# Setup-phase load order and buffering for the embedding and QKV weights, with part of the weight write-back moved into the main phase

A Trainium2 kernel in raw Bass, reviewed for correctness before it was run.

## The reference

~~~python
import numpy as np
import jax
import jax.numpy as jnp
def _softmax(x, axis=-1):
    return jax.nn.softmax(x, axis=axis)
def _gelu(x):
    return jax.nn.gelu(x, approximate=True)
def _silu(x):
    return jax.nn.silu(x)
def _sigmoid(x):
    return jax.nn.sigmoid(x)
def _layernorm(x, axis=-1, eps=1e-05):
    m = jnp.mean(x, axis=axis, keepdims=True)
    v = jnp.var(x, axis=axis, keepdims=True)
    return (x - m) / jnp.sqrt(v + eps)
def _scatter_add(tgt, idx, src, axis=0):
    return tgt.at[idx].add(src)
def _segment_sum(src, seg, n):
    return jax.ops.segment_sum(src, seg, n)
kernel_name = 'mk_cond_resid_d2_seqx_r2_08221c'
def setup_inputs(seed: int=0):
    np.random.seed(seed)
    _w = jnp.asarray
    def _rec_inputs():
        import jax
        import jax.numpy as jnp
        _rk = jax.random.key(seed)
        x = -0.0003929 + 0.9999 * jax.random.normal(jax.random.fold_in(_rk, 1), (4, 1024, 1024), jnp.float32)
        _lenS = 1024 - jax.random.randint(jax.random.fold_in(_rk, 7), (4,), 0, max(1, 1024 // 4) + 1, jnp.int32)
        _lenS2 = 1024 - jax.random.randint(jax.random.fold_in(_rk, 8), (4,), 0, max(1, 1024 // 4) + 1, jnp.int32)
        cond_2048 = 0.00782532 + 1.00527 * jax.random.normal(jax.random.fold_in(_rk, 11), (4, 1024), jnp.float32)
        return (x, cond_2048)
    x, cond_2048 = _rec_inputs()
    def _L0_cond_setup():
        import jax, jax.numpy as jnp
        import numpy as np
        HEADS = 16
        EPS = 1e-06
        def _rms_norm(x, g):
            xf = x.astype(jnp.float32)
            y = xf * jax.lax.rsqrt(jnp.mean(xf * xf, axis=-1, keepdims=True) + EPS)
            return y.astype(x.dtype) * g
        key = jax.random.key(seed)
        ks = jax.random.split(key, 6)
        b, n, dim, emb_dim = (4, 1024, 1024, 1024)
        d_head = dim // HEADS
        return {'x': jax.random.normal(ks[0], (b, n, dim), jnp.float32), 'emb': jax.random.normal(ks[1], (b, 1, emb_dim), jnp.float32), 'W_emb': jax.random.normal(ks[2], (emb_dim, 2 * dim), jnp.float32) * emb_dim ** (-0.5), 'b_emb': jnp.zeros((2 * dim,), jnp.float32), 'g_norm': jnp.ones((dim,), jnp.float32), 'W_qkv': jax.random.normal(ks[3], (dim, 3 * dim), jnp.float32) * dim ** (-0.5), 'g_q': jnp.ones((d_head,), jnp.float32), 'g_k': jnp.ones((d_head,), jnp.float32), 'W_out': jax.random.normal(ks[4], (dim, dim), jnp.float32) * dim ** (-0.5)}
    _L0_cond_all = _L0_cond_setup()
    _L0_cond_in = {k: v for k, v in _L0_cond_all.items() if k in ('W_emb', 'b_emb', 'g_norm', 'W_qkv', 'g_q', 'g_k', 'W_out')}
    del _L0_cond_all
    def _L1_cond_setup():
        import jax, jax.numpy as jnp
        import numpy as np
        key = jax.random.key(seed)
        k1, k2, k3 = jax.random.split(key, 3)
        B, L, D, K = (4, 2048, 1024, 4)
        x = jax.random.normal(k1, (B, L, D), dtype=jnp.float32)
        w = jax.random.normal(k2, (K, 1, D), dtype=jnp.float32) * 0.1
        b = jax.random.normal(k3, (D,), dtype=jnp.float32) * 0.1
        return {'x': x, 'w': w, 'b': b}
    _L1_cond_all = _L1_cond_setup()
    _L1_cond_in = {k: v for k, v in _L1_cond_all.items() if k in ('b',)}
    del _L1_cond_all
    return {'x': x, 'cond_2048': cond_2048, 'L0_cond_W_emb': _L0_cond_in['W_emb'], 'L0_cond_b_emb': _L0_cond_in['b_emb'], 'L0_cond_g_norm': _L0_cond_in['g_norm'], 'L0_cond_W_qkv': _L0_cond_in['W_qkv'], 'L0_cond_g_q': _L0_cond_in['g_q'], 'L0_cond_g_k': _L0_cond_in['g_k'], 'L0_cond_W_out': _L0_cond_in['W_out'], 'L1_cond_b': _L1_cond_in['b']}
def reference(x, cond_2048, L0_cond_W_emb, L0_cond_b_emb, L0_cond_g_norm, L0_cond_W_qkv, L0_cond_g_q, L0_cond_g_k, L0_cond_W_out, L1_cond_b):
    import jax
    import jax.numpy as jnp
    def _L0_cond_ref(x, emb, W_emb, b_emb, g_norm, W_qkv, g_q, g_k, W_out):
        import jax, jax.numpy as jnp
        import numpy as np
        HEADS = 16
        EPS = 1e-06
        def _rms_norm(x, g):
            xf = x.astype(jnp.float32)
            y = xf * jax.lax.rsqrt(jnp.mean(xf * xf, axis=-1, keepdims=True) + EPS)
            return y.astype(x.dtype) * g
        b, n, dim = x.shape
        h = HEADS
        d = dim // h
        scale_shift = emb @ W_emb + b_emb
        scale, shift = jnp.split(scale_shift, 2, axis=-1)
        xn = _rms_norm(x, g_norm) * (1.0 + scale) + shift
        qkv = xn @ W_qkv
        qkv = qkv.reshape(b, n, 3, h, d)
        q, k, v = jnp.moveaxis(qkv, 2, 0)
        q = jnp.swapaxes(q, 1, 2)
        k = jnp.swapaxes(k, 1, 2)
        v = jnp.swapaxes(v, 1, 2)
        q = _rms_norm(q, g_q)
        k = _rms_norm(k, g_k)
        logits = jnp.einsum('bhqd,bhkd->bhqk', q, k) * d ** (-0.5)
        attn = jax.nn.softmax(logits, axis=-1)
        o = jnp.einsum('bhqk,bhkd->bhqd', attn, v)
        o = jnp.swapaxes(o, 1, 2).reshape(b, n, dim)
        return o + o @ W_out
    def _L1_cond_ref(x, w, b):
        import jax, jax.numpy as jnp
        import numpy as np
        K = w.shape[0]
        D = x.shape[-1]
        y = jax.lax.conv_general_dilated(x, w, window_strides=(1,), padding=[(K - 1, 0)], feature_group_count=D, dimension_numbers=('NWC', 'WIO', 'NWC'))
        return y + b
    x = x + _L0_cond_ref(x, cond_2048[:, None, :], L0_cond_W_emb, L0_cond_b_emb, L0_cond_g_norm, L0_cond_W_qkv, L0_cond_g_q, L0_cond_g_k, L0_cond_W_out)
    x = x + _L1_cond_ref(x, cond_2048[:, None, :], L1_cond_b)
    return x
_drawn_inputs = setup_inputs
def setup_inputs(seed=0):
    import zlib
    import numpy as np
    out = dict(_drawn_inputs(seed))
    spreads = {'L0_cond_b_emb': (0.0, 0.1),
     'L0_cond_g_norm': (1.0, 0.578),
     'L0_cond_g_q': (1.0, 0.6),
     'L0_cond_g_k': (1.0, 0.6)}
    factors = {}
    for name, (base, spread) in spreads.items():
        noise = np.random.default_rng([zlib.crc32(name.encode()), seed]).standard_normal(out[name].shape)
        drawn = base * np.exp(spread * noise) if base else spread * noise
        out[name] = jnp.asarray(drawn.astype(out[name].dtype))
    for name, factor in factors.items():
        out[name] = (out[name] * factor).astype(out[name].dtype)
    return out
~~~

## The kernel before

This version passed the check below.

Parts that the change does not touch are left out, as marked.

~~~python
from contextlib import ExitStack
import numpy as np
import concourse.bass as bass
from concourse import mybir
P = 128
F32 = mybir.dt.float32
F16 = mybir.dt.float16
U32 = mybir.dt.uint32
I32 = mybir.dt.int32
ALU = mybir.AluOpType
ACT = mybir.ActivationFunctionType
AX = mybir.AxisListType
RMAX = bass.bass_isa.ReduceOp.max
EPS = 1e-6
DH = 64
LAG = 4
X_UP = 256.0
W_UP = 1024.0
QKV_DOWN = 2.0 ** -16
QK_UP = 64.0
P_SHIFT = 12 * float(np.log(2.0))
EXPONENT = 0x7F800000
TINY = 1e-30
NORM_UP = 32.0
# ... lines 25 to 28 left out
def dims(x, W_qkv):
    B, N, D = x.shape
    K = D // P
    assert N == D and K == 8 and B == 4 and W_qkv.shape == (D, 3 * D)
    return B, N, D, K
FRONT = 4
LATE = 24600
def late_chunk(late, c, K):
    size = K * 2 * 6 * DH
    return late[:, (c - FRONT) * size:(c - FRONT + 1) * size].rearrange("p (h s n) -> p h s n", h=K, s=2)
def wo_chunk(wo, c, K):
    size = K * 2 * 6 * DH
    flat = wo.rearrange("p c s n -> p (c s n)")
    return flat[:, (c - 1) * size:c * size].rearrange("p (h s n) -> p h s n", h=K, s=2)
def bass_cond_attention_conv(nc, x, cond, W_emb, b_emb, g_norm, W_qkv, g_q, g_k, W_out, b_conv, out):
    B, N, D, K = dims(x, W_qkv)
    U = B * K
    with ExitStack() as ctx:
        def sb(name, shape, dt):
            return ctx.enter_context(nc.sbuf_tensor(name, shape, dt))
        def sem(name):
            return ctx.enter_context(nc.semaphore(name))
        const = dict(
            eye32=sb("eye32", [P, P], F32), eye16=sb("eye16", [P, P], F16),
            wo=sb("wo", [P, K, 2, D], F16),
            eps_u=sb("eps_u", [P, U], F32),
            back=sb("back", [P, U], F32),
# ... lines 56 to 63 left out
        )
        shared = dict(
            w_sb=sb("w_sb", [P, K, 2, 6 * DH], F16),
            pT=sb("pT", [P, 8, 2 * K, P], F16),
            late=sb("late", [P, LATE], F16),
            rows=sb("rows", [P, 2, D], F32),
            x_rs=sb("x_rs", [P, K], F32),
            mod_rows=sb("mod_rows", [B * 2 * K, P], F32),
            w0_in=sem("w0_in"), wo_out=sem("wo_out"),
            late_out=[sem(f"late_out{i}") for i in range(2)],
        )
        w_dram = nc.dram_tensor("w_dram", [K, P, K, 2, 6 * DH], F16, kind="Internal").ap()
        xn_dram = nc.dram_tensor("xn_dram", [U - K, P, K * 2 * P], F16, kind="Internal").ap()
        o_dram = nc.dram_tensor("o_dram", [B * (K // 2) * K, P, 4 * P], F16, kind="Internal").ap()
        mod_dram = nc.dram_tensor("mod_dram", [B, 2, K, P], F32, kind="Internal").ap()
        prepare(nc, const, shared, w_dram, x, cond, W_emb, b_emb, g_norm, W_qkv, g_q, g_k, b_conv)
        main(nc, const, shared, w_dram, mod_dram, xn_dram, o_dram, x, W_qkv, W_out, out)
def prepare(nc, const, shared, w_dram, x, cond, W_emb, b_emb, g_norm, W_qkv, g_q, g_k, b_conv):
    B, N, D, K = dims(x, W_qkv)
    rows = B * K + 4 * K
    row_embb, row_g, row_cb = B * K, B * K + 2 * K, B * K + 3 * K
    w0_in, wo_out, late_out, wo = shared["w0_in"], shared["wo_out"], shared["late_out"], const["wo"]
    with ExitStack() as ctx:
        def sb(name, shape, dt):
            return ctx.enter_context(nc.sbuf_tensor(name, shape, dt))
        def psum(name, shape, dt):
            return ctx.enter_context(nc.psum_tensor(name, shape, dt))
        def sem(name):
            return ctx.enter_context(nc.semaphore(name))
        emb_w = sb("emb_w", [P, 2, 2 * D], F32)
        wq_raw = sb("wq_raw", [P, 4, 3 * D], F32)
        wq_pair = sb("wq_pair", [P, 2, K, 2, 6 * DH], F16)
        wq_inv = sb("wq_inv", [P, K], F32)
        ps_mod = psum("ps_mod", [P, 2 * D], F32)
        ps_e = psum("ps_e", [P, 2 * D], F32)
        two, up = const["mod_two"], const["mod_up"]
        x_rs = shared["x_rs"]
        flat = wo[:].rearrange("p c s n -> p (c s n)")
        dump = flat[:, 2 * K * 12 * DH:2 * K * 12 * DH + 3 * D]
        spare = flat[:, 2 * K * 12 * DH + 3 * D:2 * K * D].bitcast(F32)
        small = spare[0:rows, 0:P]
# ... lines 105 to 109 left out
        wide = spare[:, 448:512].rearrange("p (b i k) -> p b i k", b=B, i=2)
        wq_max = tiny[:, 0:K]
        wq_two = tiny[:, 8:8 + K]
        wq_ss = tiny[:, 16:16 + K]
        x_ss = tiny[:, 24:24 + K]
        top = tiny[:, 32:32 + B]
        topr = tiny[:, 36:36 + B]
        gmax = tiny[:, 40:44]
        twoi = tiny[:, 44:44 + B]
        erow = emb_w[0:B, 0, :]
        small_in = sem("small_in")
        g_in = sem("g_in")
        emb_in = [sem(f"emb_in{i}") for i in range(2)]
        wq_in = [sem(f"wq_in{i}") for i in range(4)]
        x_in = [sem(f"x_in{i}") for i in range(2)]
        wq_out = sem("wq_out")
        eye = sem("eye")
        eyed = sem("eyed")
        small_t = sem("small_t")
        small_c = sem("small_c")
        emb_mm = sem("emb_mm")
        emb_row = sem("emb_row")
        emb_t = sem("emb_t")
# ... lines 133 to 143 left out
        wq_hi = sem("wq_hi")
        wq_lo = sem("wq_lo")
        top_in = sem("top_in")
        top_all = sem("top_all")
        x_sq = sem("x_sq")
        x_ms = sem("x_ms")
        emb_v = W_emb.rearrange("(c p) n -> c p n", p=P)
        wq_v = W_qkv.rearrange("(c p) n -> c p n", p=P)
        x_t = x.rearrange("b n d -> (b n) d")
        first_x = [shared["pT"][:, i].rearrange("p c n -> p (c n)").bitcast(F32) for i in range(K)]
        block = ctx.enter_context(nc.Block())
        by_sums = (1, 3, 5)
        def pair_of(c):
            if c in (0, 3):
                return wq_pair[:, c // 3]
            return wo_chunk(wo[:], c, K) if c < FRONT else late_chunk(shared["late"], c, K)
        def by_head(c, s, j):
            return pair_of(c)[:, :, s, :].rearrange("p g (h j d) -> p g h j d", h=2, j=3)[:, :, :, j, :]
        def raw_by_head(c, j):
            return wq_raw[:, c % 4, j * D:(j + 1) * D].rearrange("p (g h d) -> p g h d", h=2, d=DH)
        @block.sync
        def _(sp):
            def load_wq(c):
                need(sp, wq_lo, c - 3)
                sp.dma_start(wq_raw[:, c % 4, :], wq_v[c]).then_inc(wq_in[c % 4], 16)
            def load_x(v):
                sp.dma_start(first_x[v], x_t[v * P:(v + 1) * P, :]).then_inc(x_in[v // 4], 16)
            def first_w(c):
                sp.wait_ge(wq_lo, c + 1)
                sp.dma_start(shared["w_sb"][:, c].rearrange("p s n -> p (s n)"),
                             pair_of(c)[:, 0].rearrange("p s n -> p (s n)")).then_inc(w0_in, 16)
            def keep_wq(c, done):
                sp.dma_start(w_dram[:, :, c].rearrange("h p s n -> p h (s n)"),
                             pair_of(c).rearrange("p h s n -> p h (s n)")).then_inc(done, 16)
            sp.dma_start(small[0:B * K, :], cond.rearrange("b (c p) -> (b c) p", p=P)).then_inc(small_in, 16)
            sp.dma_start(small[row_embb:row_g, :], b_emb.rearrange("(c p) -> c p", p=P)).then_inc(small_in, 16)
            sp.dma_start(small[row_g:row_cb, :], g_norm.rearrange("(c p) -> c p", p=P)).then_inc(small_in, 16)
            sp.dma_start(small[row_cb:rows, :], b_conv.rearrange("(c p) -> c p", p=P)).then_inc(small_in, 16)
            load_wq(0)
            sp.dma_start(gq[:, 0, :], g_q.rearrange("(a d) -> a d", a=1).to_broadcast([P, DH])).then_inc(g_in, 16)
            sp.dma_start(gq[:, 1, :], g_k.rearrange("(a d) -> a d", a=1).to_broadcast([P, DH])).then_inc(g_in, 16)
            for c in range(1, 4):
                load_wq(c)
            for c in range(4, K):
                load_wq(c)
                first_w(c - 4)
            for v in range(K):
                load_x(v)
            keep_wq(0, wq_out)
            keep_wq(3, wq_out)
            first_w(4)
            keep_wq(4, late_out[0])
            first_w(5)
            keep_wq(5, late_out[0])
            first_w(6)
            keep_wq(1, wo_out)
            first_w(7)
            sp.wait_ge(wq_out, 32)
        @block.gpsimd
        def _(pool):
            nc.gpsimd.memset(const["eye32"][:], 0.0).then_inc(eye, 1)
            nc.gpsimd.memset(const["power"][:], -0.5)
            nc.gpsimd.memset(const["carry"][:], 1.0).then_inc(eye, 1)
            pool.wait_ge(eye, 2)
            nc.gpsimd.affine_select(out=const["eye32"][:], in_=const["eye32"][:], compare_op=ALU.not_equal,
# ... lines 209 to 212 left out
            for i, c in enumerate(by_sums):
                pool.wait_ge(wq_sq, i + 1)
                nc.gpsimd.tensor_scalar(wq_ss[:, c:c + 1], wq_ss[:, c:c + 1], TINY, None, ALU.max).then_inc(wq_floor, 1)
                pool.wait_ge(wq_floor, i + 1)
                nc.gpsimd.tensor_tensor(wq_max[:, c:c + 1], wq_ss[:, c:c + 1], const["power"][:, 0:1],
                                        ALU.pow).then_inc(wq_pw, 1)
            pool.wait_ge(top_in, 1)
            nc.gpsimd.partition_all_reduce(topr[:], top[:], P, RMAX).then_inc(top_all, 1)
            pool.wait_ge(x_ms, 1)
            nc.gpsimd.tensor_tensor(x_rs[:, 0:4], x_rs[:, 0:4], const["power"][:, 0:4], ALU.pow)
        @block.scalar
        def _(act):
            def load_emb(c):
                need(act, emb_mm, c - 1)
                nc.scalar.dma_start(emb_w[:, c % 2, :], emb_v[c]).then_inc(emb_in[c % 2], 16)
            def high(c):
                act.wait_ge(wq_scaled, c + 1)
                for j in range(3):
                    nc.scalar.activation(by_head(c, 0, j), raw_by_head(c, j), ACT.Copy,
                                         scale=wq_inv[:, c:c + 1]).then_inc(wq_hi, 1)
            def wq_squares(c):
                act.wait_ge(wq_in[c % 4], 16 * (c // 4 + 1))
                need(act, wq_sq, by_sums.index(c))
                nc.scalar.activation(dump[:], wq_raw[:, c % 4, :], ACT.Square,
                                     accum_out=wq_ss[:, c:c + 1]).then_inc(wq_sq, 1)
            def x_square(v):
                act.wait_ge(x_in[v // 4], 64)
                act.wait_ge(wq_sq, len(by_sums))
                need(act, x_sq, v)
                nc.scalar.activation(dump[:, 0:D], first_x[v], ACT.Square, accum_out=x_ss[:, v:v + 1]).then_inc(x_sq, 1)
            def read_rows(k0, k1, first):
                for i in range(2):
                    act.wait_ge(mod_bc, first + i + 1)
                    nc.scalar.activation(shared["rows"][:, i, k0 * P:k1 * P],
                                         ps_mod[:, i * D + k0 * P:i * D + k1 * P], ACT.Copy).then_inc(mod_cp, 1)
            for c in range(3):
                load_emb(c)
            high(0)
            load_emb(3)
            wq_squares(1)
            load_emb(4)
            high(1)
            load_emb(5)
            high(2)
            load_emb(6)
            wq_squares(3)
            load_emb(7)
            high(3)
            high(4)
            wq_squares(5)
            high(5)
            act.wait_ge(emb_mm, K)
            nc.scalar.activation(erow, ps_e[0:B, :], ACT.Copy).then_inc(emb_row, 1)
            high(6)
            for v in range(4):
                x_square(v)
            read_rows(0, K - 1, 0)
            for v in range(4, 6):
                x_square(v)
            high(7)
            read_rows(K - 1, K, 2)
            for v in range(6, K):
                x_square(v)
        @block.tensor
        def _(pe):
            pe.wait_ge(small_in, 64)
            pe.wait_ge(eyed, 1)
            nc.tensor.transpose(ps_mod[:, 0:rows], small[:], const["eye32"][0:rows, 0:rows]).then_inc(small_t, 1)
            pe.wait_ge(small_c, 1)
            cT = smallT[:, 0:B * K].rearrange("p (b c) -> p c b", c=K)
            for c in range(K):
                pe.wait_ge(emb_in[c % 2], 16 * (c // 2 + 1))
                for n in range(4):
                    last = nc.tensor.matmul(ps_e[0:B, n * 512:(n + 1) * 512], cT[:, c, :],
                                            emb_w[:, c % 2, n * 512:(n + 1) * 512], start=(c == 0), stop=(c == K - 1))
                last.then_inc(emb_mm, 1)
            pe.wait_ge(emb_row, 1)
            for m in range(2 * K):
                last = nc.tensor.transpose(ps_e[:, m * B:(m + 1) * B], erow[:, m * P:(m + 1) * P],
                                           const["eye32"][0:B, 0:B])
            last.then_inc(emb_t, 1)
            def broadcast(k0, k1):
                for i in range(2):
                    for k in range(k0, k1):
# ... lines 297 to 309 left out
        def _(v):
            steps = [0]
            def step(ins):
                steps[0] += 1
                ins.then_inc(dve, 1)
                v.wait_ge(dve, steps[0])
            def power_of_two(out, in_):
                step(nc.vector.tensor_scalar(in_, in_, TINY, None, ALU.max))
                step(nc.vector.tensor_scalar(out.bitcast(U32), in_.bitcast(U32), EXPONENT, None, ALU.bitwise_and))
            def scale_by_maximum(c):
                v.wait_ge(wq_in[c % 4], 16 * (c // 4 + 1))
                step(nc.vector.tensor_reduce(wq_max[:, c:c + 1], wq_raw[:, c % 4, :], axis=AX.X, op=ALU.max,
                                             apply_absolute_value=True))
                power_of_two(wq_two[:, c:c + 1], wq_max[:, c:c + 1])
                step(nc.vector.reciprocal(wq_inv[:, c:c + 1], wq_two[:, c:c + 1]))
                nc.vector.tensor_scalar(wq_inv[:, c:c + 1], wq_inv[:, c:c + 1], W_UP, None,
                                        ALU.mult).then_inc(wq_scaled, 1)
            def scale_by_sums(c):
                v.wait_ge(wq_pw, by_sums.index(c) + 1)
                step(nc.vector.tensor_scalar(wq_inv[:, c:c + 1].bitcast(U32), wq_max[:, c:c + 1].bitcast(U32),
                                             EXPONENT, None, ALU.bitwise_and))
                step(nc.vector.reciprocal(wq_two[:, c:c + 1], wq_inv[:, c:c + 1]))
# ... lines 332 to 334 left out
            def lows_of(c, parts=range(3)):
# ... lines 336 to 343 left out
                if j == 2:
                    last.then_inc(wq_lo, 1)
            def weigh(k0, k1):
                for i in range(2):
# ... lines 348 to 368 left out
            step(nc.vector.tensor_tensor(const["g_qk"][:], gq[:, 0, :], gq[:, 1, :], ALU.mult))
            step(nc.vector.tensor_reduce(gmax[:, 0:1], const["g_qk"][:], axis=AX.X, op=ALU.max,
                                         apply_absolute_value=True))
            power_of_two(gmax[:, 1:2], gmax[:, 0:1])
# ... lines 373 to 399 left out
            for b in range(B):
                step(nc.vector.tensor_reduce(top[:, b:b + 1], mod[:, :, :, b], axis=AX.XY, op=ALU.max,
                                             apply_absolute_value=True))
            nc.vector.memset(gmax[:, 3:4], 1.0).then_inc(top_in, 1)
# ... lines 404 to 416 left out
            v.wait_ge(mod_t, 1)
            nc.vector.tensor_copy(shared["mod_rows"][:], ps_e[0:B * 2 * K, 512:512 + P]).then_inc(mod_c, 1)
def main(nc, const, shared, w_dram, mod_dram, xn_dram, o_dram, x, W_qkv, W_out, out):
    B, N, D, K = dims(x, W_qkv)
    U = B * K
    NS = 2 * K
    HN = N // 2
    KH = K // 2
    NG = K // 2
    QG = 2 * P
    TAPS = B
    H = TAPS - 1
    INV_UP = 2.0 ** 22
    x_t = x.rearrange("b n d -> (b n) d")
    out_t = out.rearrange("b n d -> (b n) d")
    wo_v = W_out.rearrange("(c p) n -> c p n", p=P)
    w_sb, pT, rows, late = (shared[name] for name in ("w_sb", "pT", "rows", "late"))
    w0_in, late_out, wo_out = shared["w0_in"], shared["late_out"], shared["wo_out"]
    with ExitStack() as ctx:
        def sb(name, shape, dt):
            return ctx.enter_context(nc.sbuf_tensor(name, shape, dt))
        def psum(name, shape, dt):
            return ctx.enter_context(nc.psum_tensor(name, shape, dt))
        def sem(name):
            return ctx.enter_context(nc.semaphore(name))
# ... lines 442 to 466 left out
        y_tmp = sb("y_tmp", [P, B], F32)
        stack = late[:, 0:8192].rearrange("p (a j n) -> p a j n", a=2, j=4)
        prob = late[:, 8192:12288].bitcast(F32).rearrange("p (h n) -> p h n", h=2)
        oT_in = late[:, 12288:16384].rearrange("p (c s n) -> p c s n", c=K, s=2)
        xr = late[:, 16384:18432].bitcast(F32).rearrange("p (a n) -> p a n", a=2)
        acc = late[:, 18432:20480].bitcast(F32).rearrange("p (m n) -> p m n", m=4)
        pairT = late[:, 20480:22528].rearrange("p (c n) -> p c n", n=P)
        yT = late[:, 22528:24600].bitcast(F32).rearrange("p (m n) -> p m n", m=4)
        scores = psum("scores", [P, 2, N], F32)
        values = psum("values", [P, 512], F32)
# ... lines 477 to 587 left out
        last_oT = [xn_sb[:, 2 * i:2 * i + 2].rearrange("p a c n -> p (a c n)").rearrange(
            "p (c s n) -> p c s n", c=K, s=2) for i in range(NG)]
        wo_slots = const["wo"][:].rearrange("p c s n -> p (c s n)").bitcast(F32).rearrange("p (c n) -> p c n", c=K)
        wo_raw = [wo_slots[:, c + 1] for c in range(K - 1)] + [xr.rearrange("p a n -> p (a n)")]
        w_f32 = w_sb[:].rearrange("p c s n -> p (c s n)").bitcast(F32)
# ... lines 593 to 626 left out
        def _(sp):
            def passed():
                sp.sem_inc(gate, 1)
            def load_rows(b):
                need(sp, x_mod, K * b)
                sp.wait_ge(mod_out, 16)
                sp.dma_start(rows[:].rearrange("p i n -> p (i n)"),
                             mod_dram[b].rearrange("(a i) k p -> a (i k p)", a=1).to_broadcast([P, 2 * D])
                             ).then_inc(rows_in, 16)
            def load_x(v):
                need(sp, x_lo, v)
                passed()
# ... lines 639 to 658 left out
            def load_w(w, i):
# ... lines 660 to 662 left out
                sp.dma_start(w_sb[:, cs].rearrange("p c s n -> p (c s n)"),
                             w_dram[bass.ds(w % K, 1), :, cs].rearrange("a p c s n -> (a p) (c s n)")
                             ).then_inc(w_in[i], 16)
            def load_wo(c):
                if c == 0:
                    sp.wait_ge(wo_out, 32)
                    sp.wait_ge(w1_in, 16 * (K - 1))
                if c == K - 1:
                    sp.wait_ge(late_out[1], 32)
                sp.dma_start(wo_raw[c], wo_v[c]).then_inc(wo_in[c // 2], 16)
            def load_xn(b, t):
# ... lines 674 to 689 left out
            def load_oT(T):
                need(sp, op_mm, 2 * T)
                if T == 0:
                    sp.wait_ge(late_out[1], 32)
                passed()
                sp.wait_ge(o_st, 16 * (NG * (T + K - 1) + 2))
# ... lines 696 to 718 left out
            def load_last_xr(i):
                T = U - K - 1 + i
# ... lines 721 to 725 left out
                    sp.wait_ge(xn_in[K - 1], 16 * B)
                elif i == 4:
                    sp.wait_ge(h_ss, 2 * U)
                    sp.wait_ge(x_lo, U)
                elif i < 8:
                    sp.wait_ge(qkv_mm, K * U)
                else:
                    sp.wait_ge(op_mm, 2 * (U - K - 1))
                sp.dma_start(last_xr[i], x_block(T, T % 2)).then_inc(last_xr_ld[i], 16)
            def unit(u, par, qkv, xs, outs, fins):
                w, v, T = u + 1, u + K, u - K
                more = qkv and not (static(u) and u + 2 >= U)
                batch_ends = static(u) and u // K + 1 < B
                direct = batch_ends and u % K == K - 1
                begun = not (static(u) and u == 0)
                last = u + 1 == U
                for p in range(K):
                    for h in range(2):
                        if p:
                            transpose_p(u, 2 * p - 2 + h)
                        elif begun:
                            transpose_p(u - 1, NS - 2 + h)
                    if u + 2 == U and p == 7:
                        load_last_xr(0)
                    if last:
                        for i in ((1,), (), (2,), (), (), (), (), ())[p]:
                            load_last_xr(i)
                    if u == 0:
                        load_wo(p)
                    if p == 0 and outs and par == 0:
                        load_oT(T)
                    if p == 1:
                        if begun:
                            store_o(u - 1, 2)
                        if outs and not last:
                            load_xr(T, par)
                    if p == 2:
                        if xs and direct:
                            transpose_x(v, pair, xn_sb[:, K - 1], xn_in[K - 1])
                        elif xs:
                            if u == 0:
                                sp.wait_ge(late_out[1], 32)
                            if begun:
                                sp.wait_ge(x_st, 16 * u)
# ... lines 770 to 790 left out
                    if p == 6:
                        if xs and not (static(u) and v + 1 >= U):
                            load_x(v + 1)
                        if more and not gives_early(u):
                            load_w(w + 1, 2)
# ... lines 796 to 800 left out
                    if batch_ends and u % K >= K - 2:
                        for t in (((), (), (0,), (1,), (2,), (), (3,), ()),
                                  ((4,), (5,), (6,), (), (), (), (), ()))[u % K - (K - 2)][p]:
                            load_xn(u // K + 1, t)
            sp.dma_start(mod_dram.rearrange("b i k p -> (b i k) p"), shared["mod_rows"][:]).then_inc(mod_out, 16)
            def second_w(first, last, source):
                sp.dma_start(w_sb[:, first:last], source).then_inc(w1_in, 16)
            for v in range(K):
                transpose_x(v, first_pair[v % 4], xn_sb[:, v], xn_in[v])
            sp.wait_ge(qkv_mm, K)
            second_w(0, 1, w_dram[1, :, 0:1])
            second_w(1, 2, wo_chunk(const["wo"], 1, K)[:, 1:2])
            second_w(2, 3, wo_chunk(const["wo"], 2, K)[:, 1:2])
            second_w(3, 4, w_dram[1, :, 3:4])
            sp.wait_ge(late_out[0], 32)
            second_w(4, 6, w_dram[1, :, 4:6])
            for c in (6, 7):
                second_w(c, c + 1, late_chunk(late, c, K)[:, 1:2])
            load_x(K)
            sp.dma_start(w_dram[:, :, 2].rearrange("h p s n -> p h (s n)"),
                         wo_chunk(const["wo"], 2, K).rearrange("p h s n -> p h (s n)")).then_inc(wo_out, 16)
            for c in (7, 6):
                sp.dma_start(w_dram[:, :, c].rearrange("h p s n -> p h (s n)"),
                             late_chunk(late, c, K).rearrange("p h s n -> p h (s n)")).then_inc(late_out[1], 16)
            in_units(unit, sp, load_rows)
            for h in range(2):
                transpose_p(U - 1, NS - 2 + h)
            for g in range(1, NG):
                load_last_oT(g)
                load_last_xr(2 * g + 1)
                load_last_xr(2 * g + 2)
            for T in range(U - K - 1, U):
                for hh in range(2):
# ... lines 834 to 838 left out
        def _(pe):
# ... lines 840 to 885 left out
            def project(w, t, q0, q1, fins=None):
# ... lines 887 to 897 left out
                for c in range(2 * q0, 2 * q1):
                    if t == 0 and w == 0 and c == 0:
                        pe.wait_ge(w0_in, 16 * K)
                    elif t == 0 and w == 1 and c == 0:
                        pe.wait_ge(w1_in, 16 * (K - 1))
# ... lines 903 to 919 left out
            def out_product(T, par, hh, i, oT_, xr_, free, c0=0, c1=K):
# ... lines 921 to 926 left out
                for c in range(c0, c1):
                    for a, b in ((0, 0), (0, 1), (1, 0)):
                        nc.tensor.matmul(dst, const["wo"][:, c, b, m * P:(m + 1) * P], oT_[:, c, a, :],
                                         start=(c == 0 and a == b == 0 and c1 == K), stop=False)
                if c1 < K:
# ... lines 932 to 956 left out
            def tail_product(i, hh, c0=0):
# ... lines 958 to 960 left out
                for m in range(2):
                    out_product(T, i % 2, hh, m, last_oT[g], last_xr[i + 1], free if m == 0 else (), c0)
            def keep_clock(count):
                for _ in range(count):
                    nc.tensor.matmul(proj[:, 0, :], const["eye16"][:], const["eye16"][:, 0:1].to_broadcast([P, 512]),
                                     start=True, stop=True)
            def unit(u, par, qkv, xs, outs, fins):
# ... lines 968 to 970 left out
                for p in range(K):
                    if gives_early(u) and p == 7:
                        project(w + 1, 0, 0, 4)
                    elif qkv and not outs and p == 7:
                        pe.wait_ge(qkv_ev, K * w + 7)
                        keep_clock(12)
                    score(u, p, par)
                    if p % 2 == 0 and p >= 4:
# ... lines 979 to 985 left out
                    if qkv and p == 7:
                        if gives_early(u):
                            project(w + 1, 1, 0, 4)
                        elif not outs:
                            keep_clock(8)
                        stacks(w, 1, 1, misc[:], (h_ev, 3 * w + 1))
                        stacks(w, 1, 0, proj[:, 0, :], (y_ev, 2 * T + 1) if outs else
# ... lines 993 to 1019 left out
                    if fins and p == 4:
                        out_transposes(T - 1, 1, (f_ev, 2 * T - 1))
                    if p % 2 == 1 and p >= 3:
                        attend(u, (p - 3) // 2, par, 0)
                    elif p == 1 and begun:
                        attend(u - 1, 3, 1 - par, 0)
                    if qkv and not outs and p == 5:
                        stacks(w, 0, 0, misc[:], (qkv_ev, 0))
                        stacks(w, 0, 1, proj[:, 1, :], (qkv_ev, K * w + 8))
            keep_clock(26)
            for t in range(K):
                project(0, t, 0, 4)
            stacks(0, 0, 0, misc[:], (qkv_ev, 0))
            stacks(0, 0, 1, proj[:, 1, :], (qkv_ev, K))
            pe.wait_ge(qkv_ev, K - 1)
            keep_clock(14)
            stacks(0, 1, 1, misc[:], (h_ev, 1))
            stacks(0, 1, 0, proj[:, 0, :], (qkv_ev, K - 1))
            in_units(unit, pe)
# ... lines 1039 to 1049 left out
            for i in range(2, K):
                T = U - K + i
# ... lines 1052 to 1059 left out
        def _(act):
            def exponent(u, p, h, par):
# ... lines 1062 to 1066 left out
                nc.scalar.activation(prob[:, h, :], scores[:, h, :], ACT.Exp, bias=bias[:, s:s + 1],
                                     scale=const["l_scale"][:, 0:1],
                                     accum_out=total[:, par * NS + s:par * NS + s + 1]).then_inc(exp_done, 1)
            def high(u, p, h):
                s = 2 * p + h
                act.wait_ge(exp_done, slot(u, s) + 1)
# ... lines 1073 to 1083 left out
            def squares(w, hf, free):
# ... lines 1085 to 1087 left out
                nc.scalar.activation(square[:].rearrange("p (t n) -> p t n", n=2 * DH),
                                     stage[:, hf, :, 0:2 * DH], ACT.Square).then_inc(h_sq, 1)
            def high_halves(w, hf):
                act.wait_ge(h_n, 2 * (2 * w + hf) + 2)
# ... lines 1092 to 1102 left out
            def read_stacks(w, par, hf, j, count, bank, done=h_ev):
                act.wait_ge(h_tr, 4 * w + count + 1)
                nc.scalar.activation(stack[:, par, 2 * j:2 * j + 2, hf * HN:(hf + 1) * HN],
                                     bank.bitcast(F16).rearrange("p (a n) -> p a n", a=2),
                                     ACT.Copy).then_inc(done, 1)
            def x_square(v, i, ring, buffer, loaded, dump, free):
                act.wait_ge(*loaded)
                need(act, *free)
                need(act, x_ms, v - K - ring + 1)
                need(act, x_sq, v - K)
                nc.scalar.activation(dump, buffer, ACT.Square, accum_out=msx[:, i, 0:1]).then_inc(x_sq, 1)
            def x_high(v, buffer, pair_, free):
                act.wait_ge(x_mod, v + 1)
# ... lines 1116 to 1140 left out
            def wo_high(c):
                act.wait_ge(wo_scale, 1)
                need(act, wo_lo, c)
                nc.scalar.activation(const["wo"][:, c, 0, :], wo_raw[c], ACT.Copy,
                                     scale=wo_top[:, 3:4]).then_inc(wo_hi, 1)
            def scaled_eye(T):
# ... lines 1147 to 1161 left out
            def read_last_y(i):
                T = U - 1
# ... lines 1164 to 1170 left out
            def unit(u, par, qkv, xs, outs, fins):
# ... lines 1172 to 1174 left out
                for p in range(K):
# ... lines 1176 to 1214 left out
                    elif p % 2 == 0 and begun:
                        read_inverses(u - 1, 2 + p // 2)
                    high(u, p, 0)
                    high(u, p, 1)
                    if 4 <= u < K and p in (1, 3):
                        wo_high(2 * u - 8 + p // 2)
# ... lines 1221 to 1258 left out
            def head_squares(t0, t1, done):
                act.wait_ge(qkv_ev, KH + t1)
                act.wait_ge(h_ss, 1)
                nc.scalar.activation(square[:].rearrange("p (t n) -> p t n", n=2 * DH)[:, 2 * t0:2 * t1],
                                     stage[:, 1, 2 * t0:2 * t1, 0:2 * DH], ACT.Square).then_inc(done, 1)
            def head_high(t0, t1, ready, count, done):
                act.wait_ge(ready, count)
# ... lines 1266 to 1279 left out
            head_squares(KH - 1, KH, h_sq)
            act.wait_ge(late_out[0], 32)
            read_stacks(0, 0, 0, 0, 0, misc[:])
            read_stacks(0, 0, 0, 1, 1, proj[:, 1, :])
# ... lines 1284 to 1314 left out
        def _(pool):
# ... lines 1316 to 1343 left out
            def unit(u, par, qkv, xs, outs, fins):
                w, v = u + 1, u + K
                begun = not (static(u) and u == 0)
                for p in range(K):
# ... lines 1348 to 1368 left out
                    if u == 3 and p == 1:
                        pool.wait_ge(wo_rows, 1)
                        nc.gpsimd.partition_all_reduce(wo_top[:, 1:2], wo_top[:, 0:1], P, RMAX).then_inc(wo_all, 1)
            x_rs = shared["x_rs"][:, KH:K]
            nc.gpsimd.tensor_tensor(x_rs, x_rs, const["power"][:, 0:K - KH], ALU.pow).then_inc(rs_made, 1)
            half_power(0, 0)
# ... lines 1375 to 1389 left out
        def _(dve):
            def maximum(u, p, h):
                s = 2 * p + h
                n = slot(u, s)
                dve.wait_ge(qk_done, n + 1)
                nc.vector.tensor_reduce(neg[:, s:s + 1], scores[:, h, :], axis=AX.X, op=ALU.max,
                                        negate=True).then_inc(max_done, 1)
                dve.wait_ge(max_done, n + 1)
# ... lines 1398 to 1408 left out
            def sums(w, hf):
                n = 2 * w + hf
                dve.wait_ge(h_sq, n + 1)
                nc.vector.tensor_reduce(ms[:], square[:].rearrange("p (t d) -> p t d", d=DH), axis=AX.X,
                                        op=ALU.add).then_inc(h_ss, 1)
                dve.wait_ge(h_ss, n + 1)
# ... lines 1415 to 1431 left out
            def x_multiply(v, i, buffer):
                if v < K:
                    rs_ = shared["x_rs"][:, v:v + 1]
                    if v == KH:
                        dve.wait_ge(rs_made, 1)
# ... lines 1437 to 1450 left out
            def wo_maximum(c):
# ... lines 1452 to 1454 left out
                dve.wait_ge(wo_eye, c + 1)
                nc.vector.tensor_reduce(wo_max[:, c:c + 1], wo_raw[c], axis=AX.X, op=ALU.max,
                                        apply_absolute_value=True).then_inc(wo_mx, 1)
            def wo_maxima():
                dve.wait_ge(wo_mx, K)
                nc.vector.tensor_reduce(wo_top[:, 0:1], wo_max[:], axis=AX.X, op=ALU.max).then_inc(wo_rows, 1)
            def wo_scales():
                made = [0]
# ... lines 1463 to 1466 left out
                dve.wait_ge(wo_all, 1)
                step(nc.vector.tensor_scalar(wo_top[:, 1:2], wo_top[:, 1:2], TINY, None, ALU.max))
                step(nc.vector.tensor_scalar(wo_top[:, 2:3].bitcast(U32), wo_top[:, 1:2].bitcast(U32), EXPONENT, None,
                                             ALU.bitwise_and))
# ... lines 1471 to 1602 left out
            def head_sums(t0, t1, ready, count, summed, done):
                cols = slice(4 * t0, 4 * t1)
                dve.wait_ge(ready, count)
                nc.vector.tensor_reduce(ms[:, cols], square[:, 4 * t0 * DH:4 * t1 * DH].rearrange(
                    "p (t d) -> p t d", d=DH), axis=AX.X, op=ALU.add).then_inc(summed[0], 1)
                dve.wait_ge(*summed)
                nc.vector.tensor_scalar(ms[:, cols], ms[:, cols], 1.0 / (DH * QK_UP ** 2), const["eps_u"][:, 0:1],
# ... lines 1610 to 1656 left out
_INS = ["x", "cond_2048", "L0_cond_W_emb", "L0_cond_b_emb", "L0_cond_g_norm", "L0_cond_W_qkv",
        "L0_cond_g_q", "L0_cond_g_k", "L0_cond_W_out", "L1_cond_b"]
def kernel(**inputs):
# ... lines 1660 to 1665 left out
    for name in _INS:
        a = _np.ascontiguousarray(inputs[name])
        arrays[f"in_{name}"] = a
        args.append(nc.dram_tensor(f"in_{name}", a.shape, _mybir.dt.from_np(a.dtype), kind="ExternalInput").ap())
    args.append(nc.dram_tensor("out_0", inputs["x"].shape, _mybir.dt.float32, kind="ExternalOutput").ap())
# ... lines 1671 to 1674 left out
~~~

## The change

The embedding-weight loads move from the scalar queue to the sync queue, where they interleave with the QKV-weight loads and the first weight-slab copies, ahead of the x loads. `emb_w` grows to three slots and `wq_raw` shrinks to three. The write-backs of weight chunks 5, 1, 2, 7 and 6 to `w_dram` move later, out of the way of loads that the critical path needs sooner. The W_out loads start three steps later to match, and the PE keep-warm burst before the first projection is longer.

~~~diff
--- before.py
+++ after.py
@@ -81,18 +81,18 @@
 def prepare(nc, const, shared, w_dram, x, cond, W_emb, b_emb, g_norm, W_qkv, g_q, g_k, b_conv):
     B, N, D, K = dims(x, W_qkv)
     rows = B * K + 4 * K
     row_embb, row_g, row_cb = B * K, B * K + 2 * K, B * K + 3 * K
-    w0_in, wo_out, late_out, wo = shared["w0_in"], shared["wo_out"], shared["late_out"], const["wo"]
+    w0_in, late_out, wo = shared["w0_in"], shared["late_out"], const["wo"]
     with ExitStack() as ctx:
         def sb(name, shape, dt):
             return ctx.enter_context(nc.sbuf_tensor(name, shape, dt))
         def psum(name, shape, dt):
             return ctx.enter_context(nc.psum_tensor(name, shape, dt))
         def sem(name):
             return ctx.enter_context(nc.semaphore(name))
-        emb_w = sb("emb_w", [P, 2, 2 * D], F32)
-        wq_raw = sb("wq_raw", [P, 4, 3 * D], F32)
+        emb_w = sb("emb_w", [P, 3, 2 * D], F32)
+        wq_raw = sb("wq_raw", [P, 3, 3 * D], F32)
         wq_pair = sb("wq_pair", [P, 2, K, 2, 6 * DH], F16)
         wq_inv = sb("wq_inv", [P, K], F32)
         ps_mod = psum("ps_mod", [P, 2 * D], F32)
         ps_e = psum("ps_e", [P, 2 * D], F32)
@@ -115,13 +115,13 @@
         top = tiny[:, 32:32 + B]
         topr = tiny[:, 36:36 + B]
         gmax = tiny[:, 40:44]
         twoi = tiny[:, 44:44 + B]
-        erow = emb_w[0:B, 0, :]
+        erow = emb_w[0:B, 2, :]
         small_in = sem("small_in")
         g_in = sem("g_in")
-        emb_in = [sem(f"emb_in{i}") for i in range(2)]
-        wq_in = [sem(f"wq_in{i}") for i in range(4)]
+        emb_in = [sem(f"emb_in{i}") for i in range(3)]
+        wq_in = [sem(f"wq_in{i}") for i in range(3)]
         x_in = [sem(f"x_in{i}") for i in range(2)]
         wq_out = sem("wq_out")
         eye = sem("eye")
         eyed = sem("eyed")
@@ -159,14 +159,17 @@
             return wo_chunk(wo[:], c, K) if c < FRONT else late_chunk(shared["late"], c, K)
         def by_head(c, s, j):
             return pair_of(c)[:, :, s, :].rearrange("p g (h j d) -> p g h j d", h=2, j=3)[:, :, :, j, :]
         def raw_by_head(c, j):
-            return wq_raw[:, c % 4, j * D:(j + 1) * D].rearrange("p (g h d) -> p g h d", h=2, d=DH)
+            return wq_raw[:, c % 3, j * D:(j + 1) * D].rearrange("p (g h d) -> p g h d", h=2, d=DH)
         @block.sync
         def _(sp):
             def load_wq(c):
-                need(sp, wq_lo, c - 3)
-                sp.dma_start(wq_raw[:, c % 4, :], wq_v[c]).then_inc(wq_in[c % 4], 16)
+                need(sp, wq_lo, c - 2)
+                sp.dma_start(wq_raw[:, c % 3, :], wq_v[c]).then_inc(wq_in[c % 3], 16)
+            def load_emb(c):
+                need(sp, emb_mm, c - 2)
+                sp.dma_start(emb_w[:, c % 3, :], emb_v[c]).then_inc(emb_in[c % 3], 16)
             def load_x(v):
                 sp.dma_start(first_x[v], x_t[v * P:(v + 1) * P, :]).then_inc(x_in[v // 4], 16)
             def first_w(c):
                 sp.wait_ge(wq_lo, c + 1)
@@ -181,23 +184,34 @@
             sp.dma_start(small[row_cb:rows, :], b_conv.rearrange("(c p) -> c p", p=P)).then_inc(small_in, 16)
             load_wq(0)
             sp.dma_start(gq[:, 0, :], g_q.rearrange("(a d) -> a d", a=1).to_broadcast([P, DH])).then_inc(g_in, 16)
             sp.dma_start(gq[:, 1, :], g_k.rearrange("(a d) -> a d", a=1).to_broadcast([P, DH])).then_inc(g_in, 16)
-            for c in range(1, 4):
+            load_emb(0)
+            load_emb(1)
+            load_wq(1)
+            load_emb(2)
+            load_wq(2)
+            load_emb(3)
+            for c in range(3, 6):
                 load_wq(c)
-            for c in range(4, K):
-                load_wq(c)
-                first_w(c - 4)
-            for v in range(K):
+                first_w(c - 3)
+                load_emb(c + 1)
+            load_emb(K - 1)
+            load_x(0)
+            load_x(1)
+            load_wq(6)
+            first_w(3)
+            load_x(2)
+            load_x(3)
+            load_wq(7)
+            first_w(4)
+            for v in range(4, K):
                 load_x(v)
             keep_wq(0, wq_out)
             keep_wq(3, wq_out)
-            first_w(4)
+            first_w(5)
             keep_wq(4, late_out[0])
-            first_w(5)
-            keep_wq(5, late_out[0])
             first_w(6)
-            keep_wq(1, wo_out)
             first_w(7)
             sp.wait_ge(wq_out, 32)
         @block.gpsimd
         def _(pool):
@@ -221,20 +235,17 @@
             pool.wait_ge(x_ms, 1)
             nc.gpsimd.tensor_tensor(x_rs[:, 0:4], x_rs[:, 0:4], const["power"][:, 0:4], ALU.pow)
         @block.scalar
         def _(act):
-            def load_emb(c):
-                need(act, emb_mm, c - 1)
-                nc.scalar.dma_start(emb_w[:, c % 2, :], emb_v[c]).then_inc(emb_in[c % 2], 16)
             def high(c):
                 act.wait_ge(wq_scaled, c + 1)
                 for j in range(3):
                     nc.scalar.activation(by_head(c, 0, j), raw_by_head(c, j), ACT.Copy,
                                          scale=wq_inv[:, c:c + 1]).then_inc(wq_hi, 1)
             def wq_squares(c):
-                act.wait_ge(wq_in[c % 4], 16 * (c // 4 + 1))
+                act.wait_ge(wq_in[c % 3], 16 * (c // 3 + 1))
                 need(act, wq_sq, by_sums.index(c))
-                nc.scalar.activation(dump[:], wq_raw[:, c % 4, :], ACT.Square,
+                nc.scalar.activation(dump[:], wq_raw[:, c % 3, :], ACT.Square,
                                      accum_out=wq_ss[:, c:c + 1]).then_inc(wq_sq, 1)
             def x_square(v):
                 act.wait_ge(x_in[v // 4], 64)
                 act.wait_ge(wq_sq, len(by_sums))
@@ -244,26 +255,19 @@
                 for i in range(2):
                     act.wait_ge(mod_bc, first + i + 1)
                     nc.scalar.activation(shared["rows"][:, i, k0 * P:k1 * P],
                                          ps_mod[:, i * D + k0 * P:i * D + k1 * P], ACT.Copy).then_inc(mod_cp, 1)
-            for c in range(3):
-                load_emb(c)
             high(0)
-            load_emb(3)
             wq_squares(1)
-            load_emb(4)
             high(1)
-            load_emb(5)
             high(2)
-            load_emb(6)
             wq_squares(3)
-            load_emb(7)
             high(3)
             high(4)
             wq_squares(5)
-            high(5)
             act.wait_ge(emb_mm, K)
             nc.scalar.activation(erow, ps_e[0:B, :], ACT.Copy).then_inc(emb_row, 1)
+            high(5)
             high(6)
             for v in range(4):
                 x_square(v)
             read_rows(0, K - 1, 0)
@@ -280,12 +284,12 @@
             nc.tensor.transpose(ps_mod[:, 0:rows], small[:], const["eye32"][0:rows, 0:rows]).then_inc(small_t, 1)
             pe.wait_ge(small_c, 1)
             cT = smallT[:, 0:B * K].rearrange("p (b c) -> p c b", c=K)
             for c in range(K):
-                pe.wait_ge(emb_in[c % 2], 16 * (c // 2 + 1))
+                pe.wait_ge(emb_in[c % 3], 16 * (c // 3 + 1))
                 for n in range(4):
                     last = nc.tensor.matmul(ps_e[0:B, n * 512:(n + 1) * 512], cT[:, c, :],
-                                            emb_w[:, c % 2, n * 512:(n + 1) * 512], start=(c == 0), stop=(c == K - 1))
+                                            emb_w[:, c % 3, n * 512:(n + 1) * 512], start=(c == 0), stop=(c == K - 1))
                 last.then_inc(emb_mm, 1)
             pe.wait_ge(emb_row, 1)
             for m in range(2 * K):
                 last = nc.tensor.transpose(ps_e[:, m * B:(m + 1) * B], erow[:, m * P:(m + 1) * P],
@@ -316,10 +320,10 @@
             def power_of_two(out, in_):
                 step(nc.vector.tensor_scalar(in_, in_, TINY, None, ALU.max))
                 step(nc.vector.tensor_scalar(out.bitcast(U32), in_.bitcast(U32), EXPONENT, None, ALU.bitwise_and))
             def scale_by_maximum(c):
-                v.wait_ge(wq_in[c % 4], 16 * (c // 4 + 1))
-                step(nc.vector.tensor_reduce(wq_max[:, c:c + 1], wq_raw[:, c % 4, :], axis=AX.X, op=ALU.max,
+                v.wait_ge(wq_in[c % 3], 16 * (c // 3 + 1))
+                step(nc.vector.tensor_reduce(wq_max[:, c:c + 1], wq_raw[:, c % 3, :], axis=AX.X, op=ALU.max,
                                              apply_absolute_value=True))
                 power_of_two(wq_two[:, c:c + 1], wq_max[:, c:c + 1])
                 step(nc.vector.reciprocal(wq_inv[:, c:c + 1], wq_two[:, c:c + 1]))
                 nc.vector.tensor_scalar(wq_inv[:, c:c + 1], wq_inv[:, c:c + 1], W_UP, None,
@@ -731,8 +735,15 @@
                     sp.wait_ge(qkv_mm, K * U)
                 else:
                     sp.wait_ge(op_mm, 2 * (U - K - 1))
                 sp.dma_start(last_xr[i], x_block(T, T % 2)).then_inc(last_xr_ld[i], 16)
+            def keep_late(c):
+                sp.dma_start(w_dram[:, :, c].rearrange("h p s n -> p h (s n)"),
+                             late_chunk(late, c, K).rearrange("p h s n -> p h (s n)")
+                             ).then_inc(late_out[(c - FRONT) // 2], 16)
+            def keep_wo(c):
+                sp.dma_start(w_dram[:, :, c].rearrange("h p s n -> p h (s n)"),
+                             wo_chunk(const["wo"], c, K).rearrange("p h s n -> p h (s n)")).then_inc(wo_out, 16)
             def unit(u, par, qkv, xs, outs, fins):
                 w, v, T = u + 1, u + K, u - K
                 more = qkv and not (static(u) and u + 2 >= U)
                 batch_ends = static(u) and u // K + 1 < B
@@ -749,10 +760,18 @@
                         load_last_xr(0)
                     if last:
                         for i in ((1,), (), (2,), (), (), (), (), ())[p]:
                             load_last_xr(i)
-                    if u == 0:
-                        load_wo(p)
+                    if u == 0 and p == 0:
+                        keep_late(7)
+                        keep_late(6)
+                    if u == 0 and p == 1:
+                        keep_wo(1)
+                        keep_wo(2)
+                    if u == 0 and p >= 3:
+                        load_wo(p - 3)
+                    if u == 1 and p < 3:
+                        load_wo(p + 5)
                     if p == 0 and outs and par == 0:
                         load_oT(T)
                     if p == 1:
                         if begun:
@@ -806,8 +825,10 @@
             def second_w(first, last, source):
                 sp.dma_start(w_sb[:, first:last], source).then_inc(w1_in, 16)
             for v in range(K):
                 transpose_x(v, first_pair[v % 4], xn_sb[:, v], xn_in[v])
+                if v == 1:
+                    keep_late(FRONT + 1)
             sp.wait_ge(qkv_mm, K)
             second_w(0, 1, w_dram[1, :, 0:1])
             second_w(1, 2, wo_chunk(const["wo"], 1, K)[:, 1:2])
             second_w(2, 3, wo_chunk(const["wo"], 2, K)[:, 1:2])
@@ -816,13 +837,8 @@
             second_w(4, 6, w_dram[1, :, 4:6])
             for c in (6, 7):
                 second_w(c, c + 1, late_chunk(late, c, K)[:, 1:2])
             load_x(K)
-            sp.dma_start(w_dram[:, :, 2].rearrange("h p s n -> p h (s n)"),
-                         wo_chunk(const["wo"], 2, K).rearrange("p h s n -> p h (s n)")).then_inc(wo_out, 16)
-            for c in (7, 6):
-                sp.dma_start(w_dram[:, :, c].rearrange("h p s n -> p h (s n)"),
-                             late_chunk(late, c, K).rearrange("p h s n -> p h (s n)")).then_inc(late_out[1], 16)
             in_units(unit, sp, load_rows)
             for h in range(2):
                 transpose_p(U - 1, NS - 2 + h)
             for g in range(1, NG):
@@ -1025,9 +1041,9 @@
                         attend(u - 1, 3, 1 - par, 0)
                     if qkv and not outs and p == 5:
                         stacks(w, 0, 0, misc[:], (qkv_ev, 0))
                         stacks(w, 0, 1, proj[:, 1, :], (qkv_ev, K * w + 8))
-            keep_clock(26)
+            keep_clock(36)
             for t in range(K):
                 project(0, t, 0, 4)
             stacks(0, 0, 0, misc[:], (qkv_ev, 0))
             stacks(0, 0, 1, proj[:, 1, :], (qkv_ev, K))
~~~

## The check

The check is the build for the chip, then a run in the instruction-level simulator with its race detector on. The run must end, and the outputs must be finite and agree with the reference within bounds. The ways it can end:

A. it passes
B. a data race: two accesses to the same memory (SBUF, PSUM or DRAM) that nothing orders, a PSUM bank conflict among them
C. a semaphore race: a wait that different increments can meet, or an increment or clear that is not ordered with a wait and can change what the wait sees
D. deadlock or hang: instructions wait on each other for ever, whether the build finds the cycle, the simulator stops, or the run times out
E. NaN or inf turns up in an output or on the way
F. wrong values: finite, but they differ from the reference by more than the check allows
G. a read of memory that was never written or still holds another tile's data, or an access out of bounds
H. the build refuses the kernel: no space, an operand or instruction that the hardware rules do not allow, or a check of the builder such as low-precision accumulation
I. the chip stops the program with an error

## The review, before the run

**QKV slots.** `load_wq(c)` now overwrites slot `c % 3` after `need(sp, wq_lo, c - 2)`. For c=3 that is `wq_lo >= 1`, so the lows of chunk 0 are done. Lows come after `high`, which comes after scaling, so the earlier readers on ACT and DVE are ordered. `wq_in[c % 3]` expects `16 * (c // 3 + 1)`: 16 for c=0..2, 32 for c=3..5, 48 for c=6 and 7. This matches the loads issued. Both visible waits and `raw_by_head` use `% 3`.

**Embedding slots.** `need(sp, emb_mm, c - 2)` gives `emb_mm >= 1` for c=3, which reuses slot 0. PE waits on `emb_in[c % 3]` with the same arithmetic. `erow` is now slot 2, last filled by c=5, and is written only after `act.wait_ge(emb_mm, K)`. Safe.

**Deadlock in setup.**
- `load_emb(7)` sits behind `load_wq(5)` and `first_w(2)`, so it needs `wq_lo >= 3`.
- ACT reaches its `emb_mm` wait after `high(4)` and `wq_squares(5)`. Those need loads 4 and 5, hence `wq_lo` 2 and 3.
- `high(5)` now follows `erow`, but nothing before `erow` needs lows of chunk 5.
- A cycle would form if DVE scaled chunk c before the lows of c-3. The ACT order (`wq_squares(3)` only after `high(2)`) does not bound DVE's lead, and the DVE sequence is hidden.
- `load_x(0..3)` waits at most on `wq_lo >= 4`, and `load_x(4..7)` on 5. No loop is visible.

**late_out and wo_out totals.**
- `late_out[0]`: `keep_wq(4)` in setup plus `keep_late(5)` after v==1 gives 32. ACT waits for 32 before `read_stacks` writes `stack`, and SP waits for 32 before reading `w_dram[1, :, 4:6]`.
- `late_out[1]`: chunks 7 and 6, with `(c - FRONT) // 2 == 1`, give 32.
- `wo_out`: `keep_wo(1)` and `keep_wo(2)` give 32.
- All three are waited on only at the full total, and each copy is issued before any SP wait that needs it.

**Moved w1_in wait.** `load_wo(0)` carried the `w1_in` and `wo_out` waits at p=0 and now runs at p=3. At u=0, p=2 the x transpose, whose likely target is `pairT` (late 20480:22528), waits on `late_out[1]` and not on `w1_in`. `second_w(7, 8)` reads head 1 of chunk 7, which is 18432+768 to 18432+1536, or 19200:19968. That is disjoint from `pairT`. Chunk 6's read, 13056:13824, lies in `oT_in`, which is first used at u=8.

**Later weight loads.** `load_w(2, …)` reads every `w_dram` chunk. By p=3 SP has waited for `late_out[1]` and `wo_out`. `load_w` needs `w_sb` free, and every projection tile reads all chunks, so it should come well after p=3. The visible call is at p=6.

**W_out loads.** u=0, p=3..7 loads c=0..4 and u=1, p=0..2 loads c=5..7, each once. The `c == 0` and `c == K - 1` waits remain. ACT uses them from u=4 and Pool reduces at u=3. A DVE maximum taken inside unit 0 could hang, but that is unlikely given those positions.

**SBUF layout.** Each partition gains 8192 bytes in `emb_w` and loses 12288 in `wq_raw`, so it fits. `wq_pair` moves down 4096 bytes. `first_w(0)` and `first_w(3)` read it, and setup waits only on `wq_out`. That wait existed before, but the main-phase tensors lying over `wq_pair` change. This place deserves the least trust.

**Others.** `keep_clock(36)` only adds self-contained matmuls to `proj` before the first projection. `keep_late` is defined before its use at v==1. `wo_out` has no visible use left in `prepare`. Arithmetic is unchanged.

Chances: A 0.81, B 0.07, C 0.01, D 0.06, E 0.005, F 0.015, G 0.01, H 0.015, I 0.005.

Forecast: A.

## The result

The version passed the check. It also gave the right result on a Trainium2 chip.

## Which parts matter

Each of these was run through the same check:

- the change without its part at lines 163 to 190 (from `return wq_raw[:, c % 4, j * D:(j + 1) * D].rearrange("p (g h d) -> p g`) of the kernel before: was refused by the build ("IndexError: index 3 for dimension 1 is out of range [0, 3) for [128, 3, 3072]. Note bass does not support negative indexing. /   line 79, in bass_cond_attention_conv: prepare(nc, const, shared, w_dram, x, cond, W_emb, b_emb, g_norm, W_qkv, g_q, g_k, b_conv) /   line 164, in prepare: @block.sync")

## Why

**The QKV ring shrinks from four slots to three.** `wq_raw` is now `[P, 3, 3 * D]`. `need(sp, wq_lo, c - 2)` holds load 3 until one chunk's lows are counted, and load 7 until five are. If the lows are counted in chunk order and are the last read of their chunk, as the names suggest (those lines are partly left out), each slot is refilled only after the chunk three earlier is finished with. The waits `16 * (c // 3 + 1)` give 16 for c=0..2, 32 for c=3..5 and 48 for c=6 and 7, one increment of 16 per load of that slot.

The one part-left-out run belongs here. Without the hunk at lines 163 to 190, `c % 4` indexes a three-slot buffer, and the build refuses it with "index 3 for dimension 1 is out of range [0, 3) for [128, 3, 3072]". That slip is loud. Keeping `c - 3` in `need` with three slots would not trip that index check: load 3 could overwrite chunk 0 before its lows are read, a data race (not run).

**The embedding ring.** `need(sp, emb_mm, c - 2)` makes the load into slot `c % 3` wait for the matmuls of chunk c-3. `erow` now lies in slot 2, whose last load is c=5. ACT writes it only after `act.wait_ge(emb_mm, K)`.

**Order on SP and ACT.** In SP's code, `load_emb(K - 1)` stands after `first_w(2)`, so it needs `wq_lo >= 3` and `emb_mm >= 5`. In ACT's code, `high(0)` to `high(4)` stand before the wait on `emb_mm`, and `high(5)` after it. Neither side needs `high(5)` to get past these points. Had `load_emb(K - 1)` been placed after `first_w(5)`, SP would wait there for `wq_lo >= 6`. If chunk 5's lows need `high(5)`, as the names suggest, ACT at its earlier `emb_mm` wait and SP would then block each other (not run).

**Moved write-backs.** The totals are unchanged:
- `late_out[0]` gets 16 from `keep_wq(4, late_out[0])` and 16 from `keep_late(FRONT + 1)`.
- `late_out[1]` gets 32 from chunks 7 and 6.
- `wo_out` gets 32 from chunks 1 and 2.

Every visible wait asks for 32. ACT's `act.wait_ge(late_out[0], 32)` precedes the first `read_stacks`, which writes into `stack`; `stack` is `late[:, 0:8192]`, which overlaps chunk 4 at 0:6144 and chunk 5 at 6144:12288. SP takes the same wait before it reads `w_dram[1, :, 4:6]`.

**W_out loads over chunks 1 and 2.** `wo_raw[0]` covers elements 2048:4096 of `wo`, inside chunk 1. `load_wo(0)` still waits for `wo_out` at 32 and for `w1_in` at 16·7 = 112, and seven `second_w` calls supply the 112. `keep_wo` is issued at p=1 and `load_wo(0)` at p=3. Leaving `load_wo` at p=0 would make SP wait for `wo_out` before issuing the copies that raise it: a hang on SP alone (not run).

**Not settled.** DVE's order in setup, `gives_early`, and the main tensors placed over `wq_pair` are in lines left out. The pass covers them only as a whole. The refused run shows that its hunk must go with the smaller buffer; it says nothing about ordering, nor about `keep_clock(36)` and speed.

## On a chip

The version also gave the right result on a Trainium2 chip, so little is left open beyond timings that the chip run did not meet. The Trainium skill's page "DMA: Bandwidth & Descriptors" says a completion count below the full total does not tell which bytes have landed; the visible waits on the shared semaphores `late_out`, `wo_out` and `w1_in` ask for the full total, which is read from the code.

## The review in hindsight

The forecast was right. The deciding step was counting each moved write-back against its waits: "`late_out[0]`: `keep_wq(4)` in setup plus `keep_late(5)` after v==1 gives 32", followed by the check that "each copy is issued before any SP wait that needs it". Together with the slot arithmetic for `% 3`, that addressed the races and hangs in the rings and the moved copies as far as the visible lines show them.

Its deadlock argument was weaker. "`wq_squares(3)` only after `high(2)`" does not bound the lead of DVE, and the review said that the DVE sequence is hidden. Naming a slip that would close a cycle if chunk 5's lows need `high(5)`, `load_emb(K - 1)` behind `first_w(5)`, would have shown how much room the order leaves.

For the later weight loads it concluded "it should come well after p=3". That is an expectation, because not every `load_w` call is printed. It named the tensors over `wq_pair` as the place of least trust; the race detector reported nothing there.

## What to carry to other kernels

When a ring of buffers changes size, change the slot index, the semaphore array, the expected count and the reuse distance together. A stale index was refused by the build here; a stale reuse distance has no such guard in the code shown.
When copies that raise a semaphore move later in a queue, recount the total, and check that no wait on it in the same queue now stands before them.
When several DMAs that can be in flight together share a semaphore, wait for their full total, since a partial count does not say which bytes have landed.
